# A change to a kernel

A Trainium2 kernel in raw Bass. Each change is traced through the code before it is run; then its result is given, and at the end why.

## The inputs

From the reference program:

~~~python
kernel_name = 'mk_prb_d1_jaxref_r8_32df17'
~~~

The reference program's inputs, by name, type and shape:

~~~text
L0_attn_x: float32 [8, 1024, 128]
L0_attn_W_off: float32 [128, 64]
L0_attn_b_off: float32 [64]
L0_attn_W_attn: float32 [128, 32]
L0_attn_b_attn: float32 [32]
L0_attn_W_out: float32 [128, 128]
L0_attn_b_out: float32 [128]
L0_ffn_router_w: float32 [8, 128]
L0_ffn_expert_bias: float32 [8]
L0_ffn_w1: float32 [8, 256, 128]
L0_ffn_w3: float32 [8, 256, 128]
L0_ffn_w2: float32 [8, 128, 256]
L0_ffn_sw1: float32 [2, 256, 128]
L0_ffn_sw3: float32 [2, 256, 128]
L0_ffn_sw2: float32 [2, 128, 256]
~~~

## The kernel

This version passes the check below. Parts that the changes do not touch are left out, as marked.

~~~python
from contextlib import ExitStack
import numpy as np
import concourse.bass as bass
from concourse import mybir
ALU = mybir.AluOpType
ACT = mybir.ActivationFunctionType
AX = mybir.AxisListType
F32 = mybir.dt.float32
F16 = mybir.dt.float16
I32 = mybir.dt.int32
I16 = mybir.dt.int16
U32 = mybir.dt.uint32
P = 128
BATCH, SEQ = 8, 1024
TOK = BATCH * SEQ
NT = TOK // P
BLK = 512
TPB = BLK // P
NB = TOK // BLK
TPS = SEQ // P
HEADS, POINTS = 8, 4
HP = HEADS * POINTS
E, NSH, HID = 8, 2, 256
NE = E + NSH
CHOICES = 2
PROJ = 2 * HP + E
# ... lines 27 to 29 left out
PAIRS = [(u, v) for u, lo, hi in RUNS for v in range(lo, hi)]
NPAIR = len(PAIRS)
# ... lines 32 to 35 left out
TILES = NT
# ... lines 37 to 39 left out
SLOTS = TILES * P
ROWW = 137
# ... lines 42 to 48 left out
WORDS = -(-TILES // PER_WORD)
# ... lines 50 to 55 left out
W1, W3, W2 = 0, HID, 2 * HID
WCOL = 3 * HID
UNITS = TOK // BLK * NSH * 2
ROUND = 8
PARTS = [(0, 2), (2, 5), (5, 10), (10, 16)]
PART_OF = [k for k, (lo, hi) in enumerate(PARTS) for _ in range(lo, hi)]
ROOT_AT = {1: 1, 2: 4, 3: 9}
PROJ_LAG = 5
CSUM_BLOCK = 8
ATT = 4
# ... lines 66 to 80 stand in the diff
EXTRA_FROM = 8
class Job:
    def __init__(self, t=None, i=None):
        self.t, self.i = t, i
        self.main = t is not None
# ... lines 86 to 98 left out
    job.place = q
# ... lines 100 to 140 left out
def pipeline(eng, total, unroll, peel, parts, begin=lambda g: None):
# ... lines 142 to 146 left out
        for lag, part in parts:
# ... lines 148 to 155 left out
    for s in range(unroll * full, total + last):
        if s % unroll == 0:
            begin(s // unroll)
        for lag, part in parts:
            if s - lag < total:
                part((s - lag) // unroll, (s - lag) % unroll)
def straight(lo, hi, parts):
    for s in range(lo, hi):
        for lag, part, first, last in parts:
            if first <= s - lag < last:
                part((s - lag) // ROUND, (s - lag) % ROUND)
def rounds(eng, lo, hi, parts):
    with eng.Fori(lo, hi) as g:
        for u in range(ROUND):
            for lag, part, _, _ in parts:
                part(g + (u - lag) // ROUND, (u - lag) % ROUND)
def layer_kernel(nc, x, wall, wproj, bproj, w_out, b_out, const, out, sorted_rows, y_rows):
    with ExitStack() as ctx:
        def sb(name, shape, dt):
            return ctx.enter_context(nc.sbuf_tensor(name, shape, dt))
        def sem(name):
            return ctx.enter_context(nc.semaphore(name))
        pAB = ctx.enter_context(nc.psum_tensor("pAB", [P, 4, 512], F32))
        pA, pB = pAB[:, 0:2, :], pAB[:, 2:4, :]
        pY = ctx.enter_context(nc.psum_tensor("pY", [P, 2, 512], F32))
        pV = ctx.enter_context(nc.psum_tensor("pV", [P, 2, 512], F32))
        base = sb("base", [P, NT, P], F32)
        rows = sb("rows", [P, NT, ROWW], I32)
        xT = sb("xT", [P, NB, TPB, 2, P], F16)
        wsp = sb("wsp", [P, 2, NE, WCOL], F16)
        whi, wlo = wsp[:, 0], wsp[:, 1]
        wraw = sb("wraw", [P, 2, W2], F32)
        proj = sb("proj", [P, NT, PROJ], F32)
        wp_raw = sb("wp_raw", [P, PROJ], F32)
        wp = sb("wp", [P, 2, PROJ], F16)
# ... lines 191 to 196 stand in the diff
        units = sb("units", [P, 6, 512], F32)
        silu = units[:, 0:2, :]
        xs = units[:, 0:4, :].rearrange("p r (j c) -> p r j c", j=TPB)
        hotT = units[:, 2:6, :].bitcast(F16)
        hbuf = sb("hbuf", [P, 4, 512], F32)
        second = wsp[:, :, :, W2:WCOL].bitcast(F32)
# ... lines 203 to 213 left out
        rt = early[:, 14 * NT:26 * NT].rearrange("p (k t) -> p k t", t=NT)
# ... lines 215 to 217 left out
        scratch_a = free_lo[:, 0:NT * HP]
        scratch_b = free_hi[:, 0:NT * HP]
        member = free_lo[:, 0:256].bitcast(F16).rearrange("p (e t) -> p e t", e=E)
        paired = free_lo[:, 256:1152].bitcast(F16).rearrange("p (g t) -> p g t", g=NPAIR)
        scan = free_lo[:, 1152:2944].rearrange("p (g t) -> p g t", g=NPAIR)
        place = free_hi[:, 0:NPAIR * NT].rearrange("p (g t) -> p g t", g=NPAIR)
        seg = sb("seg", [P, 3, NPAIR], F32)
        seg16 = sb("seg16", [P, 2, NPAIR], F16)
# ... lines 226 to 228 left out
        slot = sb("slot", [P, NT], I32)
# ... lines 230 to 236 left out
        tab_scr = aw_row[:, 2 * NT * HEADS:2 * NT * HEADS + (2 + 2 * E) * NPAIR].rearrange("p (m g) -> p m g", g=NPAIR)
        count = aw_row[:, 15 * P:16 * P]
        aw = rows[:].bitcast(F32).rearrange("p t w -> p (t w)")[:, AW_AT:AW_AT + AW_WORDS].rearrange(
            "p (s t g b h) -> p s t g b h", s=2, t=TPS, g=NG, b=HI16)
        parts = aw_row[:, 0:4 * BLK].rearrange("p (r t c) -> p r t c", r=4, t=2)
        unread = small[:].rearrange("p r c -> p (r c)").bitcast(F16).rearrange("p (r c) -> p r c", r=4)
        wmax = aw_row[:, 0:2 * NT * HEADS].rearrange("p (k t h) -> p k t h", k=2, h=HEADS)
# ... lines 244 to 250 stand in the diff
        proj_i16 = proj[:].bitcast(I16)
        ilo, ihi = proj_i16[:, :, 0:HP], proj_i16[:, :, HP:2 * HP]
        table = sb("table", [P, BATCH, 2, HI16 * GRP], F16)
        attn_all = sb("attn_all", [P, NT], F32)
        row_words = rows[:].rearrange("p t w -> p (t w)")
        xr_flat = row_words[:, 0:TILES * CW].bitcast(F16)
        xrT = xr_flat.rearrange("p (r s k c) -> p r s k c", r=MAIN_STEPS, s=2, k=2)
        meta = row_words[:, TILES * CW:TILES * ROWW].rearrange("p (t m) -> p t m", m=META)
# ... lines 259 to 280 left out
        w2_ready = sem("w2_ready")
# ... lines 282 to 294 left out
        row_in = [sem(f"row_in{r}") for r in range(4)]
# ... lines 296 to 298 left out
        scratch_free = sem("scratch_free")
# ... lines 300 to 308 left out
        seg_kept = sem("seg_kept")
        extras_ready = sem("extras_ready")
        spread_ready = sem("spread_ready")
        sides_done = sem("sides_done")
        sides_ready = sem("sides_ready")
        side_parts = sem("side_parts")
        share_ready = sem("share_ready")
# ... lines 316 to 322 stand in the diff
        clipped = sem("clipped")
        size_ready = sem("size_ready")
        logit_exp = sem("logit_exp")
        tsel_ready = sem("tsel_ready")
        first_done = sem("first_done")
        table_done = sem("table_done")
        table_ready = sem("table_ready")
# ... lines 330 to 335 stand in the diff
        l2 = sem("l2")
        y_read = sem("y_read")
        hot_ready = sem("hot_ready")
        aw_ready = sem("aw_ready")
        hot_turned = [sem(f"hot_turned{r}") for r in range(TURNS)]
# ... lines 341 to 364 left out
        def rows_landed(eng, step):
            n = TURN_ORDER.index(step)
            before = sum(2 if s < MAIN_STEPS else min(2, EXTRAS - 2 * (s - MAIN_STEPS)) for s in TURN_ORDER[n % AHEAD:n + 1:AHEAD])
            eng.wait_ge(d_in[n % AHEAD], 16 * before)
        block = ctx.enter_context(nc.Block())
        @block.sync
        def _(sp):
            for q in range(NQ):
                sp.dma_start(base_blk[:, NB // NQ * q:NB // NQ * (q + 1), :],
                             x_blk[NB // NQ * q:NB // NQ * (q + 1)].rearrange("i p w -> p i w")).then_inc(x_in[q], 16)
                if q == NQ // 2 - 1:
                    for r in range(2):
                        sp.dma_start(wraw[:, r, 0:W2], wall[r, :, 0:W2]).then_inc(w_in[r], 16)
            for dst, src in [(wo[:], w_out), (bo_raw[:], b_out.broadcast_to([P, P]))] + [(c[k][:], const[k]) for k in const if k != "ident"]:
                sp.dma_start(dst, src).then_inc(const_in, 16)
            for r in range(2):
                sp.dma_start(second[:, :, r, :], wall[r, :, W2:WCOL].rearrange("p (h c) -> p h c", h=2)).then_inc(w2_ready, 16)
            for i in range(NB):
                r = i % 4
                sp.wait_ge(rows_lo, i + 1)
                sp.dma_start(xT[:, i].rearrange("p j s c -> p (j s) c"), stage[:, r].rearrange("p j s c -> p (j s c)"),
                             transpose=True).then_inc(xt_in[r], 16)
                sp.dma_start(rows[:, TPB * i:TPB * (i + 1), 0:CW], stage[:, r].rearrange("p j s c -> p j (s c)").bitcast(I32)
                             ).then_inc(row_in[r], 16)
            sp.wait_ge(scratch_free, 1)
            for e in range(NSH, NE):
                sp.dma_start(second[:, :, e, :], wall[e, :, W2:WCOL].rearrange("p (h c) -> p h c", h=2)).then_inc(w2_ready, 16)
            def load_first(e):
                sp.dma_start(wraw[:, e % 2, 0:W2], wall[e, :, 0:W2]).then_inc(w_in[e % 2], 16)
            for e in range(NSH, 2 * NSH):
                sp.wait_ge(w_split, e - 1)
                load_first(e)
            for m in range(APAIRS):
                if m % 4 == 0:
                    sp.wait_ge(hot_ready, m // 4 + 1)
                if m >= TURNS:
                    sp.wait_ge(v_done, m + 1 - TURNS)
                sp.dma_start(hotT[:, m % TURNS].rearrange("p (k c) -> p k c", c=P),
                             hot[:, m // 4 % 2, 2 * (m % 4):2 * (m % 4) + 2].rearrange("p s g b h -> p (s g b h)"),
                             transpose=True).then_inc(hot_turned[m % TURNS], 16)
                if m % 4 == 3 and 2 * NSH + m // 4 < NE:
                    e = 2 * NSH + m // 4
                    sp.wait_ge(w_split, e - 1)
                    load_first(e)
            def write_block(i):
                sp.wait_ge(attn_added, i + 1)
                sp.dma_start(out_blk[i], base_blk[:, i, :]).then_inc(out_done, 16)
            def load_extra(a, landed):
                with sp.register(f"extra{a}") as tile:
# ... lines 414 to 420 stand in the diff
                    sp.wait_ge(d_l1, LAST_OF_TURN[n - AHEAD] + 1)
                if step < MAIN_STEPS:
                    sp.dma_start(meta[:, 2 * step:2 * step + 2], sorted_steps[step][:, :, CW:ROWW]).then_inc(d_in[n % AHEAD], 16)
                    sp.dma_start(xrT[:, step].rearrange("p s k c -> p s (k c)"), sorted_halves[step][:, 0:2 * P],
                                 transpose=True).then_inc(d_in[n % AHEAD], 16)
                else:
                    if step == MAIN_STEPS:
                        sp.wait_ge(hot_ready, BATCH)
                        sp.wait_ge(aw_ready, BATCH)
                        sp.wait_ge(extras_ready, 1)
# ... lines 431 to 435 left out
            sp.wait_ge(out_done, 16 * NB)
        @block.tensor
        def _(pe):
            def project(g, r):
# ... lines 440 to 443 left out
                for j in range(TPB):
                    for m, (s, w) in enumerate(((0, 0), (0, 1), (1, 0), (1, 1))):
                        mm = pe.matmul(pV[:, r % 2, j * PROJ:(j + 1) * PROJ],
                                       xT[:, i, j, s, :],
                                       wp[:, w, :], start=(m == 0), stop=(m == 3))
                mm.then_inc(proj_done, 1)
# ... lines 450 to 454 left out
            def routing_products(g, u):
                n = ROUND * g + u
                if n == SEG_UNIT:
                    pe.wait_ge(seg_ready, 1)
                    pe.matmul(pV[:, 0, 0:NPAIR], c["before"][:], seg16[:, 1, :], start=True, stop=False)
                    pe.matmul(pV[:, 0, 0:NPAIR], c["ones"][:], seg16[:, 0, :], start=False, stop=True)
                    pe.matmul(pV[:, 0, 32:32 + NPAIR], c["ones"][:], seg16[:, 0, :], start=True, stop=True)
                    pe.matmul(pV[:, 1, 32:32 + NPAIR], c["ones"][:], seg16[:, 0, :], start=True, stop=True)
                    pe.matmul(pV[0:NPAIR, 1, P:2 * P], seg16[:, 1, :], c["ones"][:], start=True, stop=True).then_inc(seg_done, 1)
                if n == TAB_UNIT:
                    pe.wait_ge(tab_ready, 1)
                    for k in range(2):
                        pe.matmul(pV[0:1, 0, (k + 2) * P:(k + 2) * P + 2 * WORDS], tab16[:, k:k + 1],
# ... lines 468 to 474 stand in the diff
                    for k in range(2):
                        mm = pe.matmul(pV[:, k, :], c["low_sel"][:],
                                       tsel[:, 8 * k:8 * k + 8, :].rearrange("p b c -> p (b c)"), start=True, stop=True)
                    mm.then_inc(table_done, 1)
            def first_products(b, u):
                n, x, h = 8 * b + u, (u // 2) % 2, u % 2
                if past(n, 2):
                    pe.wait_ge(hf_done, n - 1)
                xi = lambda s: xT[:, bass.ds(2 * b + u // 4, 1), :, s, :].rearrange("p o j c -> p (o j) c")
                for bank, col in ((pA, W1), (pB, W3)):
# ... lines 485 to 488 left out
                    mm = pe.matmul(out4, wlo[:, x, w], xi(0), start=False, stop=True)
                mm.then_inc(l1, 1)
            def second_products(b, u):
# ... lines 492 to 494 left out
                pe.wait_ge(hf_done, n + 1)
# ... lines 496 to 498 left out
                for j in range(TPB):
                    o, t = pY[:, u // 4, j * P:(j + 1) * P], slice(j * P, (j + 1) * P)
                    mm = pe.matmul(o, hbuf[:, u % 4, t], second[:, h, x, :], start=False,
                                   stop=(u % 4 == 3), skip_group_check=True)
                mm.then_inc(l2, 1)
            def pick(g, u):
                m = ROUND * (g - ATT) + u
                pe.wait_ge(hot_turned[u % TURNS], 16 * (2 * (g - ATT) + u // TURNS + 1))
                if past(m, 2):
                    pe.wait_ge(v_read, m - 1)
                for k in range(2 * NG):
                    for s in range(2):
                        mm = pe.matmul(pV[:, u % 2, k * 64:(k + 1) * 64], hotT[:, u % TURNS, k * P:(k + 1) * P],
                                       table[:, bass.ds(2 * (g - ATT) + u // 4, 1), s, :].rearrange("p o c -> p (o c)"),
                                       start=(s == 0), stop=(s == 1))
                mm.then_inc(v_done, 1)
            pe.wait_ge(w_split, NSH)
            pe.wait_ge(w2_ready, 16 * NSH)
            pe.wait_ge(small_split, 2)
            pe.wait_ge(share_set, 1)
            shared = [(0, first_products, 0, UNITS), (3, second_products, 0, UNITS)]
            routing = shared[:1] + [(0, routing_products, 0, UNITS)] + shared[1:]
            both = shared[:1] + [(2, pick, ROUND * ATT, UNITS)] + shared[1:]
            straight(0, 2 * ROUND, routing)
            rounds(pe, 2, ATT, shared[:1] + shared[1:])
            pe.wait_ge(table_ready, 1)
            straight(ROUND * ATT, ROUND * (ATT + 1), both)
            rounds(pe, ATT + 1, UNITS // ROUND, both)
            FIRST, SECOND = 2, 4
            FIRST_LEAD = SECOND - FIRST + 1
            loaded = []
            def load_experts(t):
                if t % (PER_WORD * PER_LOAD) == 0:
                    at = t // PER_WORD
                    _, now = nc.values_load_multi_w_load_instructions(
                        words[0:1, 0, at:min(at + PER_LOAD, WORDS)], engines=(mybir.EngineType.PE,), min_val=0,
                        max_val=2 ** (2 * FIELD * PER_WORD) - 1,
# ... lines 536 to 560 left out
            def spread_sides():
                pe.wait_ge(spread_ready, 1)
                pe.wait_ge(v_read, APAIRS)
                for b in range(2):
                    mm = pe.matmul(pV[:, b, :], c["ones"][:], spread.rearrange("p t m -> p (t m)")[:, b * BLK:(b + 1) * BLK],
                                   start=True, stop=True)
                mm.then_inc(sides_done, 1)
            def r_turn(g, r):
# ... lines 569 to 576 left out
                for k in range(job.experts):
                    for s in range(2):
                        mm = pe.transpose(pT16[:, job.i % 2, k, s, :], xe16[:, 2 * job.i + k, s * P:(s + 1) * P], c["ident"][:])
                mm.then_inc(d_turn, 1)
            def r_first(g, r):
                q = UNROLL * g + r
                job = JOBS[q]
                if q == 0:
                    pe.wait_ge(w_split, NE)
# ... lines 586 to 591 left out
                else:
                    pe.wait_ge(hf_done, UNITS)
                for bank, col, done in ((2 * (q % 2), W1, d_a), (2 * (q % 2) + 1, W3, d_l1)):
                    for k in range(job.experts):
                        x = lambda s: xrT[:, job.step, s, job.t % 2, :] if job.main else xeT[:, job.i % RING, k, s, :]
                        for h in range(2):
                            o = pAB[:, bank, (2 * k + h) * P:(2 * k + h + 1) * P]
                            if job.main:
                                hi, lo = (first_weight(job.t, k, s, col + h * P) for s in range(2))
                            else:
                                e = NSH + COMER[2 * job.i + k + 1]
                                hi, lo = (wsp[:, s, e, col + h * P:col + (h + 1) * P] for s in range(2))
                            pe.matmul(o, hi, x(0), start=True, stop=False)
                            pe.matmul(o, hi, x(1), start=False, stop=False)
                            mm = pe.matmul(o, lo, x(0), start=False, stop=True)
# ... lines 607 to 611 left out
            def r_second(g, r):
# ... lines 613 to 619 left out
                else:
                    pe.wait_ge(y_read, NB)
                for k in range(job.experts):
                    o = pY[:, q % 2, k * P:(k + 1) * P]
                    for h in range(2):
# ... lines 625 to 629 left out
                        mm = pe.matmul(o, hbuf[:, q % 4, c0:c0 + P], w, start=(h == 0), stop=(h == 1))
# ... lines 631 to 634 left out
                mm.then_inc(d_l2, 1)
# ... lines 636 to 646 left out
        def _(act):
            for dst, src in [(wp_raw[:], wproj), (c["ident"][:], const["ident"]), (bp[:], bproj)]:
                act.dma_start(dst, src).then_inc(first_in, 16)
            def split_high(g, r):
                act.wait_ge(w_in[r], 16 * (g + 1))
                nc.scalar.activation(whi[:, bass.ds(2 * g + r, 1), 0:W2].rearrange("p o c -> p (o c)"),
                                     wraw[:, r, 0:W2], ACT.Copy, scale=WS).then_inc(w_split_hi, 1)
            def root(k):
                part = slice(TPB * PARTS[k][0], TPB * PARTS[k][1])
                act.wait_ge(var_ready, k + 1)
                nc.scalar.activation(st[:, 5, part], st[:, 4, part], ACT.Sqrt).then_inc(root_ready, 1)
# ... lines 658 to 674 left out
            def shared_high(g, r):
                i = 4 * g + r
                if i == CSUM_BLOCK:
                    act.wait_ge(const_in, 16 * n_const)
                    nc.scalar.copy(bo[:], bo_raw[:]).then_inc(wp_hi, 1)
# ... lines 680 to 682 left out
            def exponentials(g, u):
                n = ROUND * g + u
                if n == SEG_UNIT + 1:
                    act.wait_ge(seg_done, 1)
                    nc.scalar.copy(count[0:NPAIR, :], pV[0:NPAIR, 1, P:2 * P]).then_inc(count_ready, 1)
                if n == TAB_UNIT + 1:
                    act.wait_ge(tab_done, 1)
                    nc.scalar.copy(seg_keep[:], pV[:, 1, 32:96].rearrange("p (k g) -> p k g", k=2)[:, :, 0:NPAIR]).then_inc(seg_kept, 1)
                if n == GAP_UNIT:
                    act.wait_ge(gap_ready, 1)
                    nc.scalar.activation(rt[:, 5, :], rt[:, 4, :], ACT.Exp).then_inc(gap_exp, 1)
                if n == LOGIT_UNIT:
# ... lines 695 to 700 stand in the diff
                    act.wait_ge(first_done, 1)
# ... lines 702 to 712 stand in the diff
                act.wait_ge(l1, n + 1)
                if past(n, 2):
                    act.wait_ge(hf_done, n - 1)
                nc.scalar.activation(silu[:, u % 2, :], pA[:, u % 2, :], ACT.Silu,
                                     scale=1 / (XS * WS)).then_inc(silu_done, 1)
            def sums(g, u):
                m = ROUND * (g - ATT) + u
# ... lines 720 to 726 left out
            def clear_rows(g, u):
                if u % 2:
                    i = 4 * (g - ATT) + u // 2
                    nc.scalar.activation(yt[:, bass.ds(TPB * i, TPB)], c["ident"][:].unsqueeze(1).broadcast_to([P, TPB, P]),
                                         ACT.Copy, scale=0.0).then_inc(y_cleared, 1)
            def routed_high(g, u):
                if u % 4 == 1:
                    split_high(g - (ATT - 1), u // 4)
            shared = [(0, silu_unit, 0, UNITS)]
            routing = shared[:1] + [(0, exponentials, 0, UNITS)] + shared[1:]
            both = shared + [(3, sums, ROUND * ATT, UNITS), (0, clear_rows, ROUND * ATT, UNITS),
                             (0, routed_high, ROUND * ATT, UNITS)]
            straight(0, 2 * ROUND, routing)
            rounds(act, 2, ATT, shared)
            act.wait_ge(scratch_free, 1)
            straight(ROUND * ATT, ROUND * (ATT + 1), both)
            rounds(act, ATT + 1, UNITS // ROUND, both)
            straight(UNITS, UNITS + 3, both)
            def r_xt(g, r):
                job = JOBS[UNROLL * g + r]
                if job.main:
                    return
                act.wait_ge(d_turn, job.i + 1)
                if job.i == 0:
                    act.wait_ge(v_done, APAIRS)
                if job.i >= RING:
                    act.wait_ge(d_l1, [j.place for j in JOBS if j.i == job.i - RING][0] + 1)
                nc.scalar.copy(xeT[:, job.i % RING, 0:job.experts], pT16[:, job.i % 2, 0:job.experts]).then_inc(d_xt, 1)
            def r_silu(g, r):
# ... lines 756 to 760 left out
                else:
                    act.wait_ge(hf_done, UNITS)
                    act.wait_ge(l2, UNITS)
                nc.scalar.activation(silu[:, q % 2, 0:job.cols], pAB[:, 2 * (q % 2), 0:job.cols], ACT.Silu,
                                     scale=1 / (XS * WS)).then_inc(d_silu, 1)
                if q == 1:
                    act.wait_ge(sides_done, 1)
                    nc.scalar.copy(sides.rearrange("p t k e -> p (t k e)"), pV[:].rearrange("p b c -> p (b c)")).then_inc(sides_ready, 1)
            pipeline(act, NJOB, UNROLL, NJOB // UNROLL, [(0, r_xt), (2, r_silu)])
        @block.gpsimd
        def _(pool):
            nc.gpsimd.memset(share[:], 2.0 / P).then_inc(share_set, 1)
            def rows_low(g, r):
# ... lines 774 to 776 left out
                nc.gpsimd.tensor_tensor(stage[:, r, :, 1, :], xs[:, r, :, :], stage[:, r, :, 0, :], ALU.subtract).then_inc(rows_lo, 1)
            pipeline(pool, NB, 4, 1, [(0, rows_low)])
            pool.wait_ge(const_in, 16 * n_const)
            nc.gpsimd.tensor_copy(rows[:, :, DEST], c["dest"][:]).then_inc(meta_init, 1)
            pool.wait_ge(cw_pair, 1)
            for m, (choice, k) in enumerate(((5, 8), (4, 9))):
                nc.gpsimd.tensor_tensor(r8[:, choice], r8[:, choice], rt[:, k, :].unsqueeze(2).broadcast_to([P, NT, E]),
                                        ALU.mult).then_inc(cw_part, 1)
            pool.wait_ge(cw_part, 2)
            nc.gpsimd.tensor_tensor(rows32[:, :, CW:CW + E], r8[:, 5], r8[:, 4], ALU.add).then_inc(cw_ready, 1)
            for r in range(4):
                pool.wait_ge(row_in[r], 16 * (NB // 4))
            pool.wait_ge(slot_ready, 1)
            pool.wait_ge(cw_ready, 1)
            pool.wait_ge(meta_init, 1)
            for n, t in enumerate(SORT_ORDER):
                if n < AW_ROWS:
                    pool.wait_ge(hf_done, PACE_FROM + n * (AW_UNIT - PACE_FROM) // AW_ROWS)
# ... lines 795 to 801 stand in the diff
                if t >= OUT_SEMS:
                    pool.wait_ge(d_out[t % OUT_SEMS], 16 * (t // OUT_SEMS))
                pool.sem_inc(pool_go, 1)
                pool.indirect_dma_start(out_rows, bass.IndirectOffsetOnAxis(ap=meta[:, t, DEST - CW:DEST - CW + 1].bitcast(U32), axis=0),
                                        yt[:, t], None, bounds_check=TOK - 1, oob_is_err=False,
                                        compute_op=ALU.add).then_inc(d_out[t % OUT_SEMS], 16)
            pool.wait_ge(out_done, 16 * NB)
# ... lines 809 to 814 left out
        def _(dve):
            v = nc.vector
            steps = [0]
            def then(ins):
                steps[0] += 1
                ins.then_inc(dv, 1)
                dve.wait_ge(dv, steps[0])
            def split_low(g, r):
                row = lambda a: a[:, bass.ds(2 * g + r, 1), 0:W2].rearrange("p o c -> p (o c)")
                dve.wait_ge(w_split_hi, 2 * g + r + 1)
                v.scalar_tensor_tensor(row(wlo), wraw[:, r, 0:W2], WS, row(whi), ALU.mult, ALU.subtract).then_inc(w_split, 1)
            def block_statistics(i):
                if i % (NB // NQ) == 0:
                    dve.wait_ge(x_in[i // (NB // NQ)], 16)
                for t in range(TPB * i, TPB * (i + 1)):
                    ins = v.bn_stats(stats[:, t, :], base[:, t, :])
                ins.then_inc(stats_done, 1)
            def variances(k):
                part = slice(TPB * PARTS[k][0], TPB * PARTS[k][1])
# ... lines 834 to 840 left out
                v.tensor_scalar(st[:, 4, part], st[:, 2, part], 1.0 / P / (2 * XS) ** 2, EPS / (2 * XS) ** 2,
                                ALU.mult, ALU.add).then_inc(var_ready, 1)
            def scales(part):
                row = lambda k: st[:, k, TPB * PARTS[part][0]:TPB * PARTS[part][1]]
                dve.wait_ge(root_ready, part + 1)
# ... lines 846 to 849 left out
                v.scalar_tensor_tensor(row(1), row(0), -0.5, row(7), ALU.mult, ALU.mult).then_inc(scaled, 1)
# ... lines 851 to 856 left out
            v.scalar_tensor_tensor(wp[:, 1, :], wp_raw[:], WS, wp[:, 0, :], ALU.mult, ALU.subtract).then_inc(small_split, 1)
# ... lines 858 to 860 left out
            def later_parts(g, r):
# ... lines 862 to 874 left out
                if i == NB - 1:
# ... lines 876 to 878 left out
                    v.tensor_tensor(bo[P // 2:P, :], bo_raw[P // 2:P, :], bo[P // 2:P, :], ALU.subtract).then_inc(small_split, 1)
            def rows_high(g, r):
                i = 4 * g + r
                dve.wait_ge(xs_ready, i + 1)
                if g:
                    dve.wait_ge(xt_in[r], 16 * g)
                    dve.wait_ge(row_in[r], 16 * g)
                v.tensor_copy(stage[:, r, :, 0, :], xs[:, r, :, :]).then_inc(rows_hi, 1)
            def read_projections(g, r):
                i = 4 * g + r
                dve.wait_ge(proj_done, i + 1)
                v.scalar_tensor_tensor(proj[:, bass.ds(TPB * i, TPB), :],
                                       pV[:, r % 2, 0:TPB * PROJ].rearrange("p (j c) -> p j c", c=PROJ), 1 / (XS * WS),
                                       bp[:].unsqueeze(1).broadcast_to([P, TPB, PROJ]),
                                       ALU.mult, ALU.add).then_inc(proj_read, 1)
# ... lines 894 to 898 left out
            def hf_unit(b, u):
# ... lines 900 to 903 left out
                v.scalar_tensor_tensor(hbuf[:, u % 4, :], pB[:, u % 2, :], 1 / (XS * WS), silu[:, u % 2, :],
                                       ALU.mult, ALU.mult).then_inc(hf_done, 1)
            def add_shared(b, u):
# ... lines 907 to 911 left out
                v.scalar_tensor_tensor(row, pY[:, u // 4, :], 1.0, row, ALU.mult, ALU.add).then_inc(y_read, 1)
            shared_parts = [(0, hf_unit, 0, UNITS), (4, add_shared, 0, UNITS)]
            unit = [0]
            def shared_unit():
                straight(unit[0], unit[0] + 1, shared_parts)
                unit[0] += 1
            dve.wait_ge(proj_read, NB)
# ... lines 919 to 932 left out
            v.tensor_tensor(rt[:, 4, :], rt[:, 2, :], rt[:, 0, :], ALU.subtract).then_inc(gap_ready, 1)
            shared_unit()
            v.tensor_tensor(r8[:, 4], r8[:, 1], wide8(rt[:, 3, :]), ALU.is_equal).then_inc(choice_ready, 1)
# ... lines 936 to 940 left out
            for u, lo, hi in RUNS:
                n = hi - lo
                ins = v.tensor_tensor(paired[:, first_pair:first_pair + n], member[:, lo:hi],
# ... lines 944 to 946 left out
            flat = paired.rearrange("p g t -> p (g t)")
            v.memset(seg16[:, 0, 0:1], 0.0)
            then(v.tensor_tensor_scan(scan.rearrange("p g t -> p (g t)"), flat, flat, 0.0, ALU.add, ALU.max))
            then(v.tensor_copy(seg16[:, 0, 1:NPAIR], scan[:, 0:NPAIR - 1, NT - 1]))
            v.tensor_tensor(seg16[:, 1, :], scan[:, :, NT - 1], seg16[:, 0, :], ALU.subtract).then_inc(seg_ready, 1)
            shared_unit()
            dve.wait_ge(gap_exp, 1)
            then(v.tensor_scalar(rt[:, 6, :], rt[:, 5, :], 1.0, None, ALU.add))
# ... lines 955 to 977 stand in the diff
            part = lambda k, h: pV[0:1, 0, (k + 2) * P + h * WORDS:(k + 2) * P + (h + 1) * WORDS]
            for h in range(2):
                v.tensor_scalar(words[:, h, :], part(1, h), float(2 ** FIELD), None, ALU.mult)
                then(v.tensor_copy(words[:, 2 + h, :], part(0, h)))
            for h in range(2):
# ... lines 983 to 996 stand in the diff
            same = c["same_gather"][:].unsqueeze(1).broadcast_to([P, 8, HI16 * GRP])
            for k in range(2):
                ins = v.tensor_tensor(table[:, 4 * k:4 * k + 4].rearrange("p b s c -> p (b s) c"),
# ... lines 1000 to 1014 stand in the diff
            then(v.scalar_tensor_tensor(fl[0], whole, 0.0, size, ALU.add, ALU.is_gt))
            shared_unit()
            then(v.tensor_tensor(fl[1], whole, fl[0], ALU.subtract))
            shared_unit()
            then(v.tensor_tensor(idx3, fl[1], signs, ALU.mult))
            shared_unit()
            then(v.tensor_scalar(ilo, idx3, LO16 - 1, None, ALU.bitwise_and))
            then(v.tensor_scalar(ihi, idx3, 4, HI16 - 1, ALU.logical_shift_right, ALU.bitwise_and))
            v.memset(seg[:, 0, 0:1], 0.0).then_inc(scratch_free, 1)
            shared_unit()
            def one_hot(g, u):
                batch = 2 * (g - ATT) + (u // 4 + 1)
                if u % 4 == 0 and past(batch, 2):
                    for r in range(TURNS):
                        dve.wait_ge(hot_turned[r], 16 * (batch - 1))
                src = proj_i16[:, bass.ds(TPS * batch, TPS), 0:HP].rearrange("p t (g h) -> p t g h", h=GRP)
                for k in range(LO16 // 4 * (u % 4), LO16 // 4 * (u % 4 + 1)):
                    ins = v.tensor_scalar(hot[:, (u // 4 + 1) % 2, :, :, k, :], src, float(k), None, ALU.is_equal)
                if u % 4 == 3:
                    ins.then_inc(hot_ready, 1)
            def weighted_high(g, u):
                batch, quarter = 2 * (g - ATT) + (u + 2) // 4, (u + 2) % 4
# ... lines 1037 to 1044 stand in the diff
                for k in range(HI16 // 4 * quarter, HI16 // 4 * (quarter + 1)):
                    ins = v.scalar_tensor_tensor(aw[:, (u + 2) // 4 % 2, :, :, k, :], src, float(k), w, ALU.is_equal, ALU.mult)
                if quarter == 3:
                    ins.then_inc(aw_ready, 1)
            def weigh(g, u):
                m = ROUND * (g - ATT) + u
                if past(m, 2):
                    dve.wait_ge(attn_saved, m - 1)
                if u % 4 == 0:
                    dve.wait_ge(aw_ready, 2 * (g - ATT) + (u // 4 + 1))
                dve.wait_ge(v_done, m + 1)
                v.tensor_tensor(parts[:, u % 2].rearrange("p t c -> p (t c)"), pV[:, u % 2, :],
                                aw[:, u // 4, 2 * (u % 4):2 * (u % 4) + 2].rearrange("p t g a h -> p (t g a h)"),
                                ALU.mult).then_inc(v_read, 1)
# ... lines 1059 to 1069 left out
            def extra_table():
                f = lambda k: seg[:, k, :]
                dve.wait_ge(seg_kept, 1)
# ... lines 1073 to 1078 left out
                v.scalar_tensor_tensor(active[:], f(0), 0.0, f(1), ALU.is_gt, ALU.mult).then_inc(extras_ready, 1)
            def spread_out(g, u):
                if ROUND * g + u == SPREAD_UNIT:
                    for r in range(TURNS):
                        dve.wait_ge(hot_turned[r], 16 * (BATCH - 1))
                    v.tensor_tensor(spread, c["ident"][:, 0:TILES].unsqueeze(2).broadcast_to([P, TILES, 2 * E]),
                                    tab_f[:, 2:2 + 2 * E].unsqueeze(1).broadcast_to([P, TILES, 2 * E]),
                                    ALU.mult).then_inc(spread_ready, 1)
            def table_of_extras(g, u):
                if ROUND * g + u == UNITS - 1:
                    extra_table()
            start, end = ROUND * ATT, UNITS
            both = shared_parts[:1] + [(0, one_hot, start + 4, end - 4), (2, weigh, start, end),
                                       (0, weighted_high, start, end - 2),
                                       (0, routed_low, start, end)] + shared_parts[1:]
            straight(start, start + ROUND, both)
            rounds(dve, ATT + 1, UNITS // ROUND - 1, both)
            straight(UNITS - ROUND, UNITS + 4, both + [(0, spread_out, UNITS - ROUND, UNITS), (4, table_of_extras, UNITS - ROUND, UNITS)])
            extra_tile = {}
            def load_tiles(g, r):
                first = REG_LOAD * (UNROLL * g + r) + 1
                last = min(first + REG_LOAD, NPAIR)
                if first >= last:
                    return
                dve.wait_ge(extras_ready, 1)
                _, tiles = nc.values_load_multi_w_load_instructions(
# ... lines 1105 to 1107 left out
            def r_hf(g, r):
# ... lines 1109 to 1114 left out
                v.scalar_tensor_tensor(hbuf[:, q % 4, 0:job.cols], pAB[:, 2 * (q % 2) + 1, 0:job.cols], 1 / (XS * WS), silu[:, q % 2, 0:job.cols],
                                       ALU.mult, ALU.mult).then_inc(d_hf, 1)
            def side_products(g, r):
                job = JOBS[UNROLL * g + r]
                if job.main and job.turns:
# ... lines 1120 to 1124 left out
                    v.tensor_tensor(side_scr[:, job.step % 2], meta32[:, 2 * job.step:2 * job.step + 2, 0:E].unsqueeze(2).broadcast_to([P, 2, 2, E]),
                                    sides[:, 2 * job.step:2 * job.step + 2], ALU.mult).then_inc(side_parts, 1)
            def side_sums(g, r):
                job = JOBS[UNROLL * g + r]
                if job.main and job.turns:
                    dve.wait_ge(side_parts, job.step + 1)
                    v.tensor_reduce(share_w[:, 2 * job.step:2 * job.step + 2], side_scr[:, job.step % 2], AX.X, ALU.add).then_inc(share_ready, 1)
            def extra_shares(g, r):
# ... lines 1133 to 1136 left out
                for k in range(job.experts):
                    a = 2 * job.i + k + 1
                    v.tensor_tensor(extra_w[:, a:a + 1], xe32[:, a - 1, CW + COMER[a]:CW + COMER[a] + 1], active[:, a:a + 1],
                                    ALU.mult).then_inc(extra_parts, 1)
            def y_first(g, r):
# ... lines 1142 to 1144 left out
                if q == 0:
                    dve.wait_ge(y_cleared, NB)
                if job.main:
# ... lines 1148 to 1150 left out
                    v.scalar_tensor_tensor(yt[:, job.t], pY[:, q % 2, 0:P], share_w[:, job.t, 0:1], yt[:, job.t],
                                           ALU.mult, ALU.add).then_inc(y_half, 1)
# ... lines 1153 to 1159 left out
            def y_second(g, r):
# ... lines 1161 to 1165 left out
                if job.main:
                    v.scalar_tensor_tensor(yt[:, job.t], pY[:, q % 2, P:2 * P], share_w[:, job.t, 1:2], yt[:, job.t],
                                           ALU.mult, ALU.add).then_inc(d_y, 1)
# ... lines 1169 to 1176 left out
            def r_attention(g, r):
                q = UNROLL * g + r
                for tile in range(ADDS * q, min(ADDS * (q + 1), NT)):
                    ins = add_attention(tile)
# ... lines 1181 to 1186 left out
def kernel(**inputs):
# ... lines 1188 to 1196 left out
    wall = np.concatenate([w1.transpose(0, 2, 1), w3.transpose(0, 2, 1), by_half], axis=2)
# ... lines 1198 to 1215 left out
~~~

## The check

Each version is built for the chip and then run in the instruction-level simulator with its race detector on. The run must end, and the outputs must be finite and agree with the reference within bounds. A version can fail by a data race, a semaphore race, a deadlock, NaN or inf, wrong values, a read of memory that it has not written, or a refusal by the build. The simulator fills memory that was never written with NaN and refuses most reads of bytes that still belong to an earlier tile.

## Change 1, to the kernel above

~~~diff
--- before.py
+++ after.py
@@ -66,15 +66,18 @@
 APAIRS = NT // 2
 TURNS = 4
 ROWS_UNIT = 4
-GAP_UNIT, SEG_UNIT, TAB_UNIT, TABLE_UNIT, LOGIT_UNIT, SIZE_UNIT = 3, 6, 10, 12, 12, 14
+GAP_UNIT, SEG_UNIT, TAB_UNIT, PLACE_UNIT, TABLE_UNIT = 3, 6, 8, 11, 14
+OFFSET_UNIT, LOGIT_UNIT, ABS_UNIT, WHOLE_UNIT, SIGN_UNIT = 7, 10, 13, 14, 15
 SPREAD_UNIT = UNITS - 4
 REG_LOAD = 4
 PACE_FROM, PACE = 9, 50
 AW_WORDS = 2 * TPS * HI16 * HP
 AW_AT = NT * P // 2
-AW_TILES = list(range(AW_AT // ROWW, -(-(AW_AT + AW_WORDS) // ROWW)))
-SORT_ORDER = AW_TILES + [t for t in range(NT) if t not in AW_TILES]
-AW_ROWS = len(AW_TILES)
+AW_TILES = [list(range((AW_AT + AW_WORDS // 2 * k) // ROWW, -(-(AW_AT + AW_WORDS // 2 * (k + 1)) // ROWW))) for k in range(2)]
+FIRST_SORT = AW_TILES[0]
+SECOND_SORT = [t for t in AW_TILES[1] if t not in FIRST_SORT]
+SORT_ORDER = FIRST_SORT + SECOND_SORT + [t for t in range(NT) if t not in FIRST_SORT + SECOND_SORT]
+AW_ROWS = len(FIRST_SORT) + len(SECOND_SORT)
 AW_UNIT = 27
 ADDS = 3
 AHEAD, OUT_SEMS = 8, 8
@@ -191,6 +194,7 @@
         bp = sb("bp", [P, PROJ], F32)
         wo = sb("wo", [P, P], F32)
         csum = sb("csum", [P, P], F32)
+        ident32 = sb("ident32", [P, P], F32)
         bo_raw = sb("bo_raw", [P, P], F32)
         bo = sb("bo", [P, P], F16)
         share = sb("share", [P, P], F16)
@@ -244,7 +248,7 @@
         fl16 = [free_hi[:, NT * HP:].bitcast(F16), hot_row[:, 0:NT * HP]]
         idx = free_lo[:, NT * HP:].bitcast(I16)
         size = scratch_b.rearrange("p (t k) -> p t k", k=HP)
-        whole = scratch_a.bitcast(I32).rearrange("p (t k) -> p t k", k=HP)
+        whole = scratch_a.bitcast(I16)[:, 0:NT * HP].rearrange("p (t k) -> p t k", k=HP)
         signs = hot_row[:, 2 * NT * HP:3 * NT * HP].rearrange("p (t k) -> p t k", k=HP)
         offsets = proj[:, :, 0:HP]
         weight = proj[:, :, HP:2 * HP]
@@ -316,7 +320,12 @@
         y_cleared = sem("y_cleared")
         y_half = sem("y_half")
         extra_parts = sem("extra_parts")
+        offset_ready = sem("offset_ready")
+        offset_added = sem("offset_added")
+        place_ready = sem("place_ready")
+        place_done = sem("place_done")
         slot_ready = sem("slot_ready")
+        ident_ready = sem("ident_ready")
         tab_ready = sem("tab_ready")
         tab_done = sem("tab_done")
         logit_ready = sem("logit_ready")
@@ -330,6 +339,7 @@
         csum_done = sem("csum_done")
         sorted_in = sem("sorted_in")
         first_sorted = sem("first_sorted")
+        second_sorted = sem("second_sorted")
         l1 = sem("l1")
         silu_done = sem("silu_done")
         hf_done = sem("hf_done")
@@ -414,7 +424,8 @@
                     sp.reg_load(tile, segi[0:1, 1, a:a + 1])
                     at = nc.s_assert_within(sp.snap(tile), 0, TILES - 1, skip_runtime_bounds_check_because="clamped")
                     sp.dma_start(xe[:, a - 1], sorted_tiles[bass.ds(at, 1)].rearrange("o p w -> p (o w)")).then_inc(landed, 16)
-            sp.wait_ge(first_sorted, 16 * AW_ROWS)
+            sp.wait_ge(first_sorted, 16 * len(FIRST_SORT))
+            sp.wait_ge(second_sorted, 16 * len(SECOND_SORT))
             sp.wait_ge(sorted_in, 16 * (NT - AW_ROWS))
             for n, step in enumerate(TURN_ORDER):
                 if n >= AHEAD:
@@ -468,7 +479,14 @@
                                   c["pack"][:].rearrange("p s w -> p (s w)"), start=True, stop=True)
                     pe.wait_ge(count_ready, 1)
                     pe.matmul(pV[:, 1, 64:64 + NPAIR], count[0:NPAIR, :], c["away"][0:NPAIR, :], start=True, stop=True).then_inc(tab_done, 1)
+                if n == PLACE_UNIT:
+                    pe.wait_ge(ident_ready, 1)
+                    pe.wait_ge(place_ready, 1)
+                    for a in range(NPAIR):
+                        mm = pe.matmul(pV[:, 1, 256:256 + NT], ident32[:], place[:, a, :], start=(a == 0), stop=(a == NPAIR - 1))
+                    mm.then_inc(place_done, 1)
                 if n == TABLE_UNIT:
+                    pe.wait_ge(slot_ready, 1)
                     pe.wait_ge(tsel_ready, 1)
                     pe.wait_ge(first_done, 2)
                     pe.wait_ge(seg_kept, 1)
@@ -695,6 +713,7 @@
                     act.wait_ge(logit_ready, 1)
                     nc.scalar.activation(weight, weight, ACT.Exp).then_inc(logit_exp, 1)
                 if n == ROWS_UNIT:
+                    nc.scalar.copy(ident32[:], c["ident"][:]).then_inc(ident_ready, 1)
                     for r in range(4):
                         act.wait_ge(xt_in[r], 16 * (NB // 4))
                     nc.scalar.copy(first_x[:].rearrange("p (b s) -> p b s", s=2), xT[:, 0:NB:2, 0, :, 0]).then_inc(first_done, 1)
@@ -702,11 +721,20 @@
                     for k in range(2 * BATCH):
                         a = nc.scalar.activation(tsel[:, k, :], c["high_mask"][:], ACT.Copy, scale=first_x[:, k:k + 1])
                     a.then_inc(first_done, 1)
-                if n == SIZE_UNIT:
+                for half in range(2):
+                    if n == OFFSET_UNIT + half:
+                        act.wait_ge(offset_ready, 1)
+                        for a in range(NPAIR // 2 * half, NPAIR // 2 * (half + 1)):
+                            ins = nc.scalar.activation(place[:, a, :], scan[:, a, :], ACT.Identity, bias=seg[:, 0, a:a + 1])
+                        ins.then_inc(offset_added, 1)
+                if n == ABS_UNIT:
                     act.wait_ge(clipped, 1)
+                    act.wait_ge(place_done, 1)
                     nc.scalar.activation(size, offsets, ACT.Abs).then_inc(size_ready, 1)
+                if n == WHOLE_UNIT:
                     act.wait_ge(size_ready, 1)
                     nc.scalar.copy(whole, size).then_inc(size_ready, 1)
+                if n == SIGN_UNIT:
                     nc.scalar.activation(signs, offsets, ACT.Sign).then_inc(size_ready, 1)
             def silu_unit(b, u):
                 n = 8 * b + u
@@ -795,7 +823,8 @@
                 else:
                     pool.wait_ge(hf_done, AW_UNIT + (n - AW_ROWS) * (PACE_FROM + PACE - AW_UNIT) // (NT - AW_ROWS))
                 pool.indirect_dma_start(sorted_rows, bass.IndirectOffsetOnAxis(ap=slot[:, t:t + 1].bitcast(U32), axis=0),
-                                        rows[:, t, :], None, bounds_check=SLOTS - 1).then_inc(first_sorted if n < AW_ROWS else sorted_in, 16)
+                                        rows[:, t, :], None, bounds_check=SLOTS - 1
+                                        ).then_inc(first_sorted if t in FIRST_SORT else second_sorted if t in SECOND_SORT else sorted_in, 16)
             def r_send(job):
                 t = job.t
                 pool.wait_ge(d_y, max(job.place, LAST_EXTRA) + 1)
@@ -955,23 +984,29 @@
             then(v.reciprocal(rt[:, 8, :], rt[:, 6, :]))
             v.tensor_tensor(rt[:, 9, :], rt[:, 8, :], rt[:, 5, :], ALU.mult).then_inc(cw_pair, 1)
             shared_unit()
+            weight4 = weight.rearrange("p t (h k) -> p t h k", k=POINTS)
+            wide4 = lambda a: a.unsqueeze(3).broadcast_to([P, NT, HEADS, POINTS])
+            then(v.tensor_reduce(wmax[:, 0], weight4, AX.X, ALU.max))
+            shared_unit()
             assert unit[0] >= SEG_UNIT
             dve.wait_ge(seg_done, 1)
-            then(v.scalar_tensor_tensor(seg[:, 0, :], pV[:, 0, 0:NPAIR], -1.0, seg16[:, 0, :], ALU.add, ALU.subtract))
-            then(v.tensor_tensor(place, scan, seg[:, 0, :].unsqueeze(2).broadcast_to([P, NPAIR, NT]), ALU.add))
-            shared_unit()
-            then(v.tensor_tensor(place, place, paired, ALU.mult))
-            then(v.tensor_reduce(rt[:, 0, :], place.rearrange("p g t -> p t g"), AX.X, ALU.add))
-            v.tensor_copy(slot[:], rt[:, 0, :]).then_inc(slot_ready, 1)
-            shared_unit()
+            v.scalar_tensor_tensor(seg[:, 0, :], pV[:, 0, 0:NPAIR], -1.0, seg16[:, 0, :], ALU.add, ALU.subtract).then_inc(offset_ready, 1)
             then(v.scalar_tensor_tensor(tab_scr, pV[:, 0, 32:32 + NPAIR].unsqueeze(1).broadcast_to([P, 2 + 2 * E, NPAIR]),
                                         c["tile_start"][:], c["pair_step"][:], ALU.is_le, ALU.mult))
             then(v.tensor_reduce(tab_f[:], tab_scr, AX.X, ALU.add))
             v.tensor_copy(tab16[:], tab_f[:, 0:2]).then_inc(tab_ready, 1)
             shared_unit()
-            weight4 = weight.rearrange("p t (h k) -> p t h k", k=POINTS)
-            wide4 = lambda a: a.unsqueeze(3).broadcast_to([P, NT, HEADS, POINTS])
-            then(v.tensor_reduce(wmax[:, 0], weight4, AX.X, ALU.max))
+            v.tensor_tensor(weight4, weight4, wide4(wmax[:, 0]), ALU.subtract).then_inc(logit_ready, 1)
+            shared_unit()
+            fl = [a.rearrange("p (t k) -> p t k", k=HP) for a in fl16]
+            idx3 = idx.rearrange("p (t k) -> p t k", k=HP)
+            for r in range(4):
+                dve.wait_ge(row_in[r], 16 * (NB // 4))
+            v.tensor_scalar(offsets, offsets, 127.5, -128.0, ALU.min, ALU.max).then_inc(clipped, 1)
+            shared_unit()
+            assert unit[0] > OFFSET_UNIT + 1
+            dve.wait_ge(offset_added, 2)
+            v.tensor_tensor(place, place, paired, ALU.mult).then_inc(place_ready, 1)
             shared_unit()
             assert unit[0] >= TAB_UNIT
             dve.wait_ge(tab_done, 1)
@@ -983,14 +1018,18 @@
                 then(v.tensor_tensor(words[:, h, :], words[:, h, :], words[:, 2 + h, :], ALU.bitwise_or))
             then(v.tensor_scalar(words[:, 1, :], words[:, 1, :], 2 * HALF * FIELD, None, ALU.logical_shift_left))
             then(v.tensor_tensor(words[:, 0, :], words[:, 0, :], words[:, 1, :], ALU.bitwise_or))
-            v.memset(seg[:, 0, 1:2], 0.0).then_inc(tsel_ready, 1)
-            v.tensor_tensor(weight4, weight4, wide4(wmax[:, 0]), ALU.subtract).then_inc(logit_ready, 1)
-            shared_unit()
-            fl = [a.rearrange("p (t k) -> p t k", k=HP) for a in fl16]
-            idx3 = idx.rearrange("p (t k) -> p t k", k=HP)
-            for r in range(4):
-                dve.wait_ge(row_in[r], 16 * (NB // 4))
-            v.tensor_scalar(offsets, offsets, 127.5, -128.0, ALU.min, ALU.max).then_inc(clipped, 1)
+            v.memset(seg[:, 2, 1:2], 0.0).then_inc(tsel_ready, 1)
+            shared_unit()
+            assert unit[0] >= LOGIT_UNIT
+            dve.wait_ge(logit_exp, 1)
+            then(v.tensor_reduce(wmax[:, 1], weight4, AX.X, ALU.add))
+            shared_unit()
+            assert unit[0] > PLACE_UNIT
+            dve.wait_ge(place_done, 1)
+            v.tensor_copy(slot[:], pV[:, 1, 256:256 + NT]).then_inc(slot_ready, 1)
+            then(v.reciprocal(wmax[:, 0], wmax[:, 1]))
+            shared_unit()
+            then(v.tensor_tensor(weight4, weight4, wide4(wmax[:, 0]), ALU.mult))
             shared_unit()
             assert unit[0] >= TABLE_UNIT
             dve.wait_ge(table_done, 1)
@@ -1000,15 +1039,7 @@
                                       pV[:, k, :].rearrange("p (g c) -> p g c", g=8), same, ALU.mult)
             ins.then_inc(table_ready, 1)
             shared_unit()
-            assert unit[0] >= LOGIT_UNIT
-            dve.wait_ge(logit_exp, 1)
-            then(v.tensor_reduce(wmax[:, 1], weight4, AX.X, ALU.add))
-            shared_unit()
-            then(v.reciprocal(wmax[:, 0], wmax[:, 1]))
-            shared_unit()
-            then(v.tensor_tensor(weight4, weight4, wide4(wmax[:, 0]), ALU.mult))
-            shared_unit()
-            assert unit[0] >= SIZE_UNIT
+            assert unit[0] >= SIGN_UNIT
             dve.wait_ge(clipped, 1)
             dve.wait_ge(size_ready, 3)
             dve.wait_ge(cw_ready, 1)
@@ -1037,8 +1068,10 @@
                 if quarter == 0:
                     if past(batch, 2):
                         dve.wait_ge(v_read, 4 * (batch - 1))
+                    elif batch == 0:
+                        dve.wait_ge(first_sorted, 16 * len(FIRST_SORT))
                     else:
-                        dve.wait_ge(first_sorted, 16 * AW_ROWS)
+                        dve.wait_ge(second_sorted, 16 * len(SECOND_SORT))
                 tiles = bass.ds(TPS * batch, TPS)
                 src = proj_i16[:, tiles, HP:2 * HP].rearrange("p t (g h) -> p t g h", h=GRP)
                 w = proj[:, tiles, HP:2 * HP].rearrange("p t (g h) -> p t g h", h=GRP)
~~~

### Trace

**Step 1. Inventory.**
- Constants: TAB_UNIT goes from 10 to 8 and TABLE_UNIT from 12 to 14. PLACE 11, OFFSET 7, LOGIT 10, ABS 13, WHOLE 14 and SIGN 15 are new or moved. AW_TILES is split in two.
- `ident32` adds 512 bytes per partition. `whole` becomes int16.
- New semaphores: offset_ready, offset_added, place_ready, place_done, ident_ready, second_sorted.
- SP waits on both sort semaphores.
- PE adds 28 matmuls into pV bank 1, columns 256:320. The table products also wait for slot_ready.
- ACT adds the ident32 copy, two halves of offset additions into `place`, and a split of Abs, whole and Sign.
- Pool picks among three semaphores for the sort DMAs.
- DVE is reordered; `slot` now comes from PSUM; the marker memset moves to seg[:,2,1:2]; `weighted_high` waits per half.

**Step 2. Shapes.** `paired` spans 896 words, or 1792 fp16 elements, which is 28 × 64. So NPAIR = 28, the halves are 0..13 and 14..27, and all pairs are covered. `place` is 1792 fp32 words at free_hi[0:1792].

**Step 3. Is slot the same number?** Before, slot was the sum over a of (scan + seg0) * paired. Now ACT forms scan + bias with `bias=seg[:, 0, a:a + 1]`, DVE multiplies by `paired`, and PE sums ident32.T @ place[:,a,:] over 28 matmuls with start only at a = 0. Operands are fp32 on both sides with a 64-column output in one bank, and the values are integers of a few thousand. Start clears the written bits of bank 1, but no other open group accumulates there. The values agree.

**Step 4. Order through place.** ACT waits offset_ready, which follows seg0 on DVE. The scan write completed before, through `then`. DVE waits `offset_added, 2`, which is both halves. PE waits place_ready and ident_ready. ACT's Abs overwrites free_hi[0:2048] (`size`) only after `act.wait_ge(place_done, 1)`. The int16 `whole` lies in free_lo[0:1024], over member and paired, and is written after Abs, so the DVE read of paired is ordered too. What else aliases free_hi is left out; the former code wrote those bytes at about the same point.

**Step 5. DVE unit counts and asserts.** Let x be the old count at the SEG assert. The old asserts require x+4 >= 10, so x >= 6. The new code has one more shared unit before, so the count is x+1 >= 7. From 7: tab_ready at 7, logit_ready at 8, clipped at 9, place_ready at 10 (>8), the TAB assert at 11, LOGIT at 12, PLACE at 13 (>11), TABLE at 15, SIGN at 16. All asserts hold.

**Step 6. Deadlock?** ACT blocked in unit 7 has finished silu 0..7, so DVE can reach 8 units; offset_ready needs 7 (8 if x = 7). PE blocked at 8 has issued first products 0..8, and tab_ready needs the same 7 or 8 units. ACT at 7 copies count before it waits for offset_ready, so count_ready does not depend on it. ACT at 10 needs logit_ready at DVE 8. PE at 11 needs place_ready at DVE 10, with l1 at 12. ACT at 13 needs place_done from PE 11. PE at 14 needs slot_ready at DVE 13. DVE at 16 needs Sign from ACT 15. No cycle appears. If x were 8 or more, ACT at 7 would block DVE. The DVE lines that fix x are partly left out, but old TAB and TABLE asserts are tight at 6, which favours a small x.

**Step 7. PSUM bank 1.** Seg and tab products there are read by ACT: count at unit 7, closed by count_ready, then seg_keep at unit 9. Could the place matmuls in PE unit 11 overlap the seg_keep copy? The columns differ, 32:96 against 256:320, but the bank and quadrants are shared, and the Trainium skill's PSUM page says such a PE write against a ScalarE read collides. PE does not wait seg_kept at PLACE. `first_products(11)` waits hf_done 10, hence silu 9, which precedes the seg_keep copy on ACT. place_ready comes after DVE unit x+4. With x = 6 that covers hf unit 9 only, so no printed semaphore orders it. With x = 7 it covers hf unit 10, so silu 10, which sits behind the copy in ACT's FIFO. In time, the copy follows silu 9 directly, while hf unit 9, a multiply and further first products stand before PLACE. The copy's inputs arrive at PE unit 8. An actual overlap is unlikely; a detector of unordered bank accesses could object. It stays the main doubt.

**Step 8. Other pV users.** DVE reads bank 0 at 32:60 before tab_ready, so PE's tab products are ordered. DVE reads slot from bank 1 before slot_ready, which TABLE now waits for. tsel_ready covers the bank 0 words, and seg_kept the ACT read.

**Step 9. seg marker.** The memset at seg[:,2,1:2] no longer touches row 0, which ACT reads as bias. extra_table rewrites rows much later; its lines are partly left out.

**Step 10. Softmax.** wmax[:,0] is made with `then`, subtracted before logit_ready, and overwritten by the reciprocal after the logit_exp wait. The row-sum, reciprocal and product each use `then`. aw_row[0:1024] is disjoint from tab_scr, at 1024:1528, and from count, at 1920:2048.

**Step 11. Sizes and signs.** Clipped magnitudes are at most 128, so int16 holds them. The correction `whole > size` then subtract is unchanged. size_ready counts 1, 2, 3 and DVE waits 3. The row_in waits still precede the clip.

**Step 12. Sort split.** The 64-column picks give HI16·GRP = 64 and the hot columns LO16·GRP = 128; with HP = 32 and TPS = 8, AW_WORDS = 4096. The first half is words 4096..6143, tiles 29..44 (16). The second is 6144..8191, tiles 44..59, of which 45..59 (15) remain. Batch 1 also overlaps tile 44, but batch 0's `first_sorted` wait came earlier on DVE. Batch 0 uses aw slot 0, and batch 1 slot 1. Both waits are for full totals, 256 and 240, so no partial DMA count is trusted. Pool's pacing needs at most hf_done 26, within the units before batch 0's weights start near 30.

**Step 13. ident32.** ACT copies it from c["ident"]; its first_in wait is in left-out lines, and ACT already handles that load. 512 bytes is small growth, and the total cannot be formed.

**Step 14. Weighing.** No certain fault was found. The riskiest new access is the place accumulation in pV bank 1: its data is closed by `pe.wait_ge(place_ready, 1)` and `slot_ready`, while the seg_keep neighbour rests on the unit distance through hf_done. The forecast is a pass, with a bank race as the runner-up.

Verdict before the run: it passes the check (chance of passing: 73 in 100).

### Result

The version failed with a data race.

~~~text
PsumBankConflict: PSUM bank conflict (core 0): PE WRITE(pV) and the earlier Activation READ(pV) both use PSUM bank 7, partitions 0-31, and nothing orders them: the earlier instruction is Activation instruction #134 and engine PE is only synchronized with Activation instructions through #133.
Prior Instruction I-13347 : ACT TensorCopy wait:S[tab_done]>=1 out=[dt.float32@seg_keep_set:[[56, 128], [1, 56]]] in=[dt.float32@pV_set+544:[[1024, 128], [32, 2], [1, 28]]]  update:S[seg_kept]++1
Current Instruction I-1008 :  PE Matmult wait:S[place_ready]>=1 out=[dt.float32@pV_set+768:[[1024, 128], [1, 64]]] in=[dt.float32@wsp_set+768:[[7680, 128], [1, 64]], dt.float32@ident32_set:[[128, 128], [1, 128]]] start_tensor_calc=True stop_tensor_calc=False tile_size=(128, 128) tile_position=(0, 0) 
~~~

## Why change 1 failed

Another version passed the same check. Against the failing version (the hunks that bear on the fault; 6 others are left out):

~~~diff
--- before.py
+++ after.py
@@ -481,6 +478,7 @@
                     pe.matmul(pV[:, 1, 64:64 + NPAIR], count[0:NPAIR, :], c["away"][0:NPAIR, :], start=True, stop=True).then_inc(tab_done, 1)
                 if n == PLACE_UNIT:
                     pe.wait_ge(ident_ready, 1)
+                    pe.wait_ge(seg_kept, 1)
                     pe.wait_ge(place_ready, 1)
                     for a in range(NPAIR):
                         mm = pe.matmul(pV[:, 1, 256:256 + NT], ident32[:], place[:, a, :], start=(a == 0), stop=(a == NPAIR - 1))
~~~

`pV` starts after four `pAB` and two `pY` banks, so its second bank is PSUM bank 7. ACT's `seg_keep` copy reads it from offset 544 (512 + 32). The first new place product writes it from offset 768 (512 + 256). The columns are disjoint but the bank is the same.

The copy runs at `n == TAB_UNIT + 1`, unit 9, after silu 9 on ACT's queue. The new block at PE unit 11 waits only for `ident_ready` (ACT unit 4) and `place_ready`. `first_products(11)` waits for `hf_done` 10, whose last producer needs silu 9. That is likely Activation #133, with the copy #134, as "only synchronized ... through #133" says.

In the earlier kernel, PE's next `pV` write after the tab products was the table product, behind `pe.wait_ge(seg_kept, 1)`.

The repair puts `pe.wait_ge(seg_kept, 1)` before the place products. That increment is attached to the copy itself, so this cures the fault. The copy itself waits for `tab_done` from PE unit 8, and silu 9, ahead of it on ACT's queue, waits for the first products of PE unit 9. Both come before PE unit 11, so the wait closes no cycle in the printed lines.

The rule is in both the message and the Trainium skill's PSUM page: guard by bank and quadrant, not by address. By that page a ScalarE read that meets a TensorE write raises an error and can return wrong data. Whether they would overlap on a chip is not run.

The trace in hindsight. Step 7 named the exact pair, banks and missing wait, and with x = 6 found that "no printed semaphore orders it". It then let timing decide: "An actual overlap is unlikely". The check asks whether something orders the two accesses, so distance in time closes nothing.

It also left x open between 6 and 7. Step 5 showed that the old asserts are tight at 6, and step 6 itself favoured a small x. At 6, `place_ready` follows hf unit 9, hence silu 9, one ACT instruction short of the copy, which agrees with #133 against #134. The lines that fix x are partly left out, but even an order through silu 10 would have been an accident of unit counts. `pe.wait_ge(seg_kept, 1)` stood only in the `TABLE_UNIT` block, three units after the new writer.

Step 14 repeated the error by resting the neighbour "on the unit distance through hf_done" and ranking the race as runner-up. No certain second fault was named.

To carry over. When a change adds a TensorE write to a PSUM bank between an existing read by another engine and the wait that used to cover it, find a semaphore chain from that read's completion to the new write. Disjoint columns, or a gap of some units in time, are not such a chain.
